# A change to a kernel

A Trainium2 kernel in raw Bass. Each change is traced through the code before it is run; then its result is given, and at the end why.

## The kernel

This version passes the check below.

~~~python
from contextlib import ExitStack
import numpy as np
import concourse.bass as bass
from concourse import mybir
F32 = mybir.dt.float32
F32R = mybir.dt.float32r
ALU = mybir.AluOpType
ACT = mybir.ActivationFunctionType
AX = mybir.AxisListType
C = 192
CA, CB = 128, 64
NH, HD, WS = 6, 32, 8
N = WS * WS
G, CG = 32, 6
EPS = 1e-5
NF = 94
HID = 256
ROWS = 4
STAT = 512
LOAD = 4096
HALF = 3 * C // 2
BIAS_ROWS = (64, 96)
NLOAD = 3
def fourier():
    n = np.arange(WS)
    rows, cols = np.meshgrid(n, n, indexing="ij")
    forward, inverse = [], []
    scale = HD ** -0.5 / N
    for u in range(WS):
        for v in range(WS):
            if (-u % WS, -v % WS) < (u, v):
                continue
            theta = (2 * np.pi / WS * ((u * rows + v * cols) % WS)).ravel()
            c, s = np.cos(theta), np.sin(theta)
            if (-u % WS, -v % WS) == (u, v):
                forward.append(np.round(c))
                inverse.append(scale * np.round(c))
            else:
                forward += [c, -s, c - s]
                inverse += [2 * scale * (c + s), 2 * scale * (s - c), -2 * scale * s]
    return np.array(forward).T, np.array(inverse)
def constants(B):
    forward, inverse = fourier()
    coords = np.stack(np.meshgrid(np.arange(WS), np.arange(WS), indexing="ij")).reshape(2, -1)
    rp = (coords[:, :, None] - coords[:, None, :]).astype(np.float32)
    rp = np.sign(rp) * np.log1p(np.abs(rp))
    channel, group = np.arange(C), np.arange(min(B * G, 128))
    return {
        "fwd": np.tile(forward, (2, 1)),
        "inv": inverse,
        "rp": rp.transpose(0, 2, 1).reshape(2, N * N),
        "ident": np.eye(128),
        "spread": group[:, None] % G == np.concatenate([channel, channel[CA:]])[None] // CG,
        "image": group[:, None] // G == np.arange(len(group) // G)[None],
        "mates": (channel[:, None] // CG == channel[None] // CG) / CG,
    }
def program(nc, x, out, w):
    B, _, H, W = x.shape
    assert W == 128 and H % 16 == 0 and H // ROWS % 4 == 0
    NP = H * W // 128
    SPAIRS = W // 16
    UN = 2 * SPAIRS
    NB = NP // UN
    LAST = 4
    PW = W + 2
    NCH = H // ROWS
    CE = ROWS * W
    TG = min(B * G, 128)
    NT = B * G // TG
    NIMG = TG // G
    GS = CG * H * W
    NL = GS // LOAD
    assert NL % NLOAD == 0
    with ExitStack() as ctx:
        def sb(name, shape, dtype=F32):
            return ctx.enter_context(nc.sbuf_tensor(name, shape, dtype))
        def ps(name, banks):
            return ctx.enter_context(nc.psum_tensor(name, [128, 512 * banks], F32))
        def sem(name):
            return ctx.enter_context(nc.semaphore(name))
        plane = (H + 2) * PW
        x1 = sb("x1", [128, max(2 * plane, 3 * N * N + NLOAD * LOAD + GS // STAT * 6 + 768)])
        x1a = x1[:, 0:plane].rearrange("p (r c) -> p r c", c=PW)
        x1b = x1[0:CB, plane:2 * plane].rearrange("p (r c) -> p r c", c=PW)
        xs = sb("xs", [128, 2, 2, WS * W])
        wq = sb("wq", [128, 2, 3 * C])
        wnh, wnl = sb("wnh", [128, 2, 3 * C], F32R), sb("wnl", [128, 2, 3 * C], F32R)
        wp = sb("wp", [128, 2, C])
        wm = sb("wm", [128, 2, C])
        mn = sb("mn", [128, 2, C])
        qkvb = sb("qkvb_row", [1, 3 * C])
        shared = sb("shared", [128, 2688])
        at = [0]
        def share(*dims):
            n = int(np.prod(dims))
            at[0] += n
            a = shared[:, at[0] - n:at[0]]
            if len(dims) == 1:
                return a
            names = "abcd"[:len(dims)]
            return a.rearrange(f"p ({' '.join(names)}) -> p {' '.join(names)}", **dict(zip(names, dims)))
        probs = share(2, NH, N)
        probsT = share(3, 2, N)
        qh, prod = share(2, C)[0:NF], share(3, 2, 2, HD)[0:NF]
        bn1 = share(2, 2 * NCH, 6)
        wn = shared[:, 0:6 * C].rearrange("p (t n) -> p t n", t=2)
        negmean = shared[:, 6 * C:6 * C + 256].rearrange("p (t n) -> p t n", t=2)
        biasrow = shared[:, 6 * C + 256:9 * C + 256]
        assert max(at[0], 9 * C + 256) <= 2688
        diag = shared[:, 0:4 * (ROWS + 1) * (W + 1)].rearrange("p (t k r c) -> p t k r c", t=2, k=2, c=W + 1)
        pb, mb, mc = sb("pb", [128, 2]), sb("mb", [128, 2]), sb("mc", [128, 2])
        fwdh, fwdl = sb("fwdh", [128, NF], F32R), sb("fwdl", [128, NF], F32R)
        inv = sb("inv_sb", [NF, N])
        ident, ones = sb("ident_sb", [128, 128]), sb("ones", [128, 128])
        spread, image = sb("spread_sb", [TG, 256]), sb("image_sb", [TG, NIMG])
        mates = sb("mates_sb", [128, 2, C])
        posb = sb("posb", [128, NH, N])
        gst, gsel = sb("gst", [TG, 8]), sb("gsel", [TG, 2, NIMG])
        st0 = sb("st0", [128, 2, 2, B + 1])
        sm = sb("sm", [128, 8, 2])
        xh, xl, xhl = (sb(name, [128, 2, 128], F32R) for name in ("xh", "xl", "xhl"))
        xhb = sb("xhb", [128, 2, 128], F32R)
        vt = sb("vt", [N, 2, 3, 2, 2, HD])
        vbd = sb("vbd", [128, 4, 2, 3, 64])
        vT = sb("vT", [128, 3, 2, N])
        obd = sb("obd", [128, 3, 2, N])
        yT = sb("yT", [128, 256])
        qk = sb("qk", [128, 2, 2 * C], F32R)
        smax, ssum, srec = sb("smax", [128, 2, NH]), sb("ssum", [128, 2, NH]), sb("srec", [128, 2, NH])
        rp = x1[0:2, 0:N * N]
        tail = 3 * N * N + NLOAD * LOAD + GS // STAT * 6
        fwd, mb1 = x1[:, tail:tail + NF], x1[:, tail + NF:tail + NF + 2]
        mw2 = x1[:, tail + NF + 2:][:, 0:2 * NH].rearrange("p (t h) -> p t h", t=2)
        mw1, mb2 = x1[0:2, tail + 128:tail + 128 + HID], x1[0:1, tail + 128 + HID:tail + 128 + HID + N * NH]
        hid = x1[:, N * N:3 * N * N].rearrange("p (t n) -> p t n", t=2)
        ld = x1[0:TG, 3 * N * N:3 * N * N + NLOAD * LOAD].rearrange("p (k n) -> p k n", k=NLOAD)
        bn0 = x1[0:TG, 3 * N * N + NLOAD * LOAD:][:, 0:GS // STAT * 6].rearrange("p (k n) -> p k n", n=6)
        def z(t, k):
            return xs[0:CA if t == 0 else CB, t, 0, k * CE:(k + 1) * CE]
        def x1_under(k):
            return xs[CB:128, 1, 0, k * CE:(k + 1) * CE]
        def res(t, k):
            return xs[0:CA if t == 0 else CB, t, 1, k * CE:(k + 1) * CE]
        b_q, b_t, b_o, b_s, b_p = ps("b_q", 2), ps("b_t", 2), ps("b_o", 1), ps("b_s", 2), ps("b_p", 1)
        half = [b_q[:, 0:HALF], b_q[:, 512:512 + HALF]]
        b_v = b_q[:, 512:1024]
        b_r = b_s[:, 512:1024]
        const_in = sem("const_in")
        z_free = sem("z_free")
        ld_in = [sem(f"ld_in{k}") for k in range(NLOAD)]
        strip_in = [sem(f"strip_in{k}") for k in range(2)]
        out_sent = [sem(f"out_sent{k}") for k in range(2)]
        sbuf_zero, hid_mm, hid_relu, pos_mm = map(sem, ("sbuf_zero", "hid_mm", "hid_relu", "pos_mm"))
        ld_read, gsel_done, spread_mm, spread_out = map(sem, ("ld_read", "gsel_done", "spread_mm", "spread_out"))
        dve_chain, var_done, sqrt_done = map(sem, ("dve_chain", "var_done", "sqrt_done"))
        norm0_w, bias_mm, bias_done = map(sem, ("norm0_w", "bias_mm", "bias_done"))
        border_w, mc_done, st_mean, st_dev, norm1_w, mean_mm, dev_mm, mbias_mm = map(sem, (
            "border_w", "mc_done", "st_mean", "st_dev", "norm1_w", "mean_mm", "dev_mm", "mbias_mm"))
        qkv_mm, t_mm, vT_mm, s_mm, pT_mm, y_mm, proj_mm, o_mm = map(sem, (
            "qkv_mm", "t_mm", "vT_mm", "s_mm", "pT_mm", "y_mm", "proj_mm", "o_mm"))
        v1_out, v_out, lo_out, prod_done, s_out, max_done, sum_done, rec_done, x1_done = map(sem, (
            "v1_out", "v_out", "lo_out", "prod_done", "s_out", "max_done", "sum_done", "rec_done", "x1_done"))
        (hi_out, xh_done, xl_done, xhl_done, qh_out, vT_out, exp_done, pT_out, yT_out, oT_out, vbd_act,
         vbd_dve) = map(sem, (
            "hi_out", "xh_done", "xl_done", "xhl_done", "qh_out", "vT_out", "exp_done", "pT_out", "yT_out", "oT_out",
            "vbd_act", "vbd_dve"))
        sub_done, norm_done = map(sem, ("sub_done", "norm_done"))
        diag_done, nb_done, z_done, under_done, merge_mm, fin_a, fin_b = map(sem, (
            "diag_done", "nb_done", "z_done", "under_done", "merge_mm", "fin_a", "fin_b"))
        loads = [
            (wq[:, 0], w["wqkvT"][0:CA]), (wq[0:CB, 1], w["wqkvT"][CA:C]),
            (wq[CB:128, 1], w["wqkvT"][CA:C]),
            (wp[:, 0], w["projT"][0:CA]), (wp[0:CB, 1], w["projT"][CA:C]),
            (wm[:, 0], w["mergeT"][0:CA]), (wm[0:CB, 1], w["mergeT"][CA:C]),
            (mates[:, 0], w["mates"][0:CA]), (mates[0:CB, 1], w["mates"][CA:C]),
            (pb[:, 0:1], w["projb"][0:CA]), (pb[0:CB, 1:2], w["projb"][CA:C]),
            (mb[:, 0:1], w["mergeb"][0:CA]), (mb[0:CB, 1:2], w["mergeb"][CA:C]),
            (qkvb[:, :], w["qkvb"]), (fwd, w["fwd"]),
            (inv[:, :], w["inv"]), (ident[:, :], w["ident"]), (spread[:, :], w["spread"]),
            (image[:, :], w["image"]), (rp, w["rp"]), (mw1, w["w1"]), (mb1, w["b1"]),
            (mw2, w["w2"].rearrange("(t p) h -> p t h", p=128)), (mb2, w["b2"]),
        ]
        def pair_loop(eng, b, stages, last=LAST):
            for j in range(UN):
                stages(j, b * NP + j, 0, lambda lag, j=j: lag <= j)
            with eng.Fori(1, NB) as d:
                for j in range(UN):
                    stages(j, b * NP + d * UN + j, d * 2, lambda lag: True)
            for j in range(last):
                stages(j, b * NP + NP + j, 2 * NB, lambda lag, j=j: lag > j)
        def ahead(early, first, late):
            def all_three(j, g, s, on):
                early(j - 1, g - 1, s, lambda lag: on(lag + 1))
                if on(0):
                    first(j, g, s, on)
                late(j - 1, g - 1, s, lambda lag: on(lag + 1))
            return all_three
        def chunk_loop(eng, b, stages):
            for q in range(4):
                stages(q % 2, b * NCH + q, q, q < 2)
            with eng.Fori(1, NCH // 4) as d:
                for q in range(4):
                    stages(q % 2, b * NCH + d * 4 + q, d * 4 + q, False)
        def pixels(t, k, c):
            return xs[0:CA if t == 0 else CB, t, k, :].rearrange("p (r w c) -> p w r c", r=WS, c=WS)[:, c:c + 2]
        block = ctx.enter_context(nc.Block())
        @block.sync
        def _(sp):
            for dst, src in loads:
                sp.dma_start(dst, src).then_inc(const_in, 16)
            xg = x.rearrange("b (g c) h w -> (b g) (c h w)", g=G)
            for t in range(NT):
                for c in range(NL):
                    n = t * NL + c
                    if n >= NLOAD:
                        sp.wait_ge(ld_read, n - NLOAD + 1)
                    sp.dma_start(ld[:, n % NLOAD, :], xg[t * TG:(t + 1) * TG, c * LOAD:(c + 1) * LOAD]
                                 ).then_inc(ld_in[n % NLOAD], 16)
            for k in range(2):
                sp.sem_inc(out_sent[k], 1)
            def strip(b, s, k):
                rows = bass.ds(s * WS, WS)
                sp.dma_start(xs[:, 0, k, :].rearrange("p (r c) -> p r c", c=W), x[b, 0:CA, rows, :]
                             ).then_inc(strip_in[k], 16)
                sp.dma_start(xs[0:CB, 1, k, :].rearrange("p (r c) -> p r c", c=W), x[b, CA:C, rows, :]
                             ).then_inc(strip_in[k], 16)
            with sp.Fori(0, B) as b:
                sp.wait_ge(z_free, b + 1)
                strip(b, 0, 0)
                for k in range(2):
                    sp.wait_ge(out_sent[k], b * (16 * NCH) + 1)
                strip(b, 1, 1)
                with sp.Fori(1, NB) as d:
                    for k in range(2):
                        sp.wait_ge(x1_done, b * NP + d * UN + ((k + 1) * SPAIRS - UN))
                        strip(b, d * 2 + k, k)
                def send(k, n, q, first):
                    rows = bass.ds(q * ROWS, ROWS)
                    sp.wait_ge(fin_a, n + 1)
                    sp.dma_start(out[b, 0:CA, rows, :], res(0, k).rearrange("p (r c) -> p r c", c=W)
                                 ).then_inc(out_sent[k], 16)
                    sp.wait_ge(fin_b, n + 1)
                    sp.dma_start(out[b, CA:C, rows, :], res(1, k).rearrange("p (r c) -> p r c", c=W)
                                 ).then_inc(out_sent[k], 16)
                chunk_loop(sp, b, send)
            for k in range(2):
                sp.wait_ge(out_sent[k], B * 16 * NCH + 1)
        @block.tensor
        def _(pe):
            mm = nc.tensor.matmul
            pe.wait_ge(const_in, 16 * len(loads))
            pe.wait_ge(sbuf_zero, 1)
            for k in range(N * N // 512):
                for t in range(2):
                    if k:
                        pe.wait_ge(hid_relu, 2 * k + t - 1)
                    mm(b_t[:, t * 512:(t + 1) * 512], mw1[:, t * 128:(t + 1) * 128],
                       rp[:, k * 512:(k + 1) * 512], start=True, stop=True).then_inc(hid_mm, 1)
            pe.wait_ge(hid_relu, 2 * (N * N // 512))
            for m in range(N):
                for t in range(2):
                    for side in range(2):
                        mm(b_q[side * N:(side + 1) * N, m * NH:(m + 1) * NH], hid[:, t, m * N:(m + 1) * N],
                           mw2[:, t, :], start=(m == 0 and t == 0), stop=False, skip_group_check=True)
            mm(b_q[:, 0:N * NH], ones[0:1, :], mb2, start=False, stop=True,
               skip_group_check=True).then_inc(pos_mm, 1)
            for t in range(NT):
                pe.wait_ge(gsel_done, t + 1)
                rhs = gsel[:, :, :].rearrange("p s i -> p (s i)")
                if t:
                    pe.wait_ge(spread_out, t)
                mm(b_v[:, 0:2 * NIMG], spread[:, 0:CA], rhs, start=True, stop=True)
                mm(b_v[:, 64:64 + 2 * NIMG], spread[:, CA:256], rhs, start=True, stop=True).then_inc(spread_mm, 1)
            def bias(b):
                pe.wait_ge(norm0_w, b + 1)
                for o, lo in zip(half, (0, HALF)):
                    m = mm(o, ones[0:1, :], qkvb[:, lo:lo + HALF], start=True, stop=False)
                    if lo == 0:
                        m.then_inc(z_free, 1)
                    mm(o, negmean[:, 0, :], wn[:, 0, lo:lo + HALF], start=False, stop=False)
                    last = mm(o, negmean[0:CB, 1, :], wn[0:CB, 1, lo:lo + HALF], start=False, stop=True)
                last.then_inc(bias_mm, 1)
            bias(0)
            with pe.Fori(0, B) as b:
                pe.wait_ge(bias_done, b + 1)
                def stages(j, g, s, on):
                    if on(3):
                        pe.wait_ge(norm_done, g - 2)
                        if on(4):
                            pe.wait_ge(yT_out, g - 3)
                        for t in range(3):
                            last = nc.tensor.transpose(
                                b_p[:, t * 128:(t + 1) * 128],
                                probs[:, (j - 3) % 2, 2 * t:2 * t + 2, :].rearrange("p h m -> p (h m)"), ident[:, :])
                        last.then_inc(pT_mm, 1)
                    if on(0):
                        pe.wait_ge(xh_done, g + 1)
                        e = j % 2
                        products = [(xh[:, e, :], wnh, 0), (xh[:, e, :], wnl, 0), (xhb[:, e, :], wnh, 1),
                                    (xl[:, e, :], wnh, 0), (xhl[:, e, :], wnl, 1)]
                        for o, lo in zip(half, (0, HALF)):
                            if lo and on(1):
                                pe.wait_ge(vT_out, g)
                            for n, (xx, ww, t) in enumerate(products):
                                if not lo and n == 3:
                                    pe.wait_ge(xl_done, g + 1)
                                    pe.wait_ge(xhl_done, g + 1)
                                last = mm(o, xx, ww[:, t, lo:lo + HALF], start=(n == 0), stop=(n == 4))
                        last.then_inc(qkv_mm, 1)
                    if on(4):
                        pe.wait_ge(yT_out, g - 3)
                        if on(5):
                            pe.wait_ge(x1_done, g - 4)
                        ya = yT[:, 0:128].rearrange("p (w r c) -> p r w c", w=2, c=WS)
                        yb = yT[0:CB, 128:256].rearrange("p (w r c) -> p r w c", w=2, c=WS)
                        mm(b_r[:, 0:128], wp[:, 0, 0:CA], ya, start=True, stop=False)
                        mm(b_r[:, 0:128], wp[0:CB, 1, 0:CA], yb, start=False, stop=True)
                        mm(b_r[0:CB, 128:256], wp[:, 0, CA:C], ya, start=True, stop=False)
                        mm(b_r[0:CB, 128:256], wp[0:CB, 1, CA:C], yb, start=False, stop=True).then_inc(proj_mm, 1)
                    if on(1):
                        pe.wait_ge(prod_done, g * 2)
                        if on(2):
                            pe.wait_ge(oT_out, g - 1)
                        for t in range(3):
                            last = mm(b_o[:, t * N:(t + 1) * N],
                                      prod[:, t, :, :, :].rearrange("p h w d -> p (h w d)"), inv[:, :],
                                      start=True, stop=True)
                        last.then_inc(o_mm, 1)
                    if on(0):
                        for win in range(2):
                            pe.wait_ge(lo_out, g * 2 + win + 1)
                            if win and not on(1):
                                pe.wait_ge(v_out, g + 1)
                            o = b_t[0:NF, win * 512:win * 512 + 2 * C]
                            mm(o, fwdh[:, :], qk[:, win, :], start=True, stop=False)
                            mm(o, fwdl[:, :], qk[:, win, :], start=False, stop=True).then_inc(t_mm, 1)
                    if on(3):
                        pe.wait_ge(pT_out, g - 2)
                        pe.wait_ge(vbd_act, g - 2)
                        pe.wait_ge(vbd_dve, g - 2)
                        for t in range(3):
                            p, c = (t % 2) * 64, (t // 2) * 128
                            for win in range(2):
                                last = mm(b_p[p:p + 64, c + win * N:c + (win + 1) * N], vbd[:, (j - 3) % 4, win, t, :],
                                          probsT[:, t, win, :], start=True, stop=True)
                        last.then_inc(y_mm, 1)
                    if on(1):
                        pe.wait_ge(vT_out, g)
                        pe.wait_ge(oT_out, g)
                        if on(2):
                            pe.wait_ge(s_out, g - 1)
                        if on(0):
                            pe.wait_ge(v_out, g + 1)
                        for t in range(3):
                            last = mm(b_s[:, t * 128:(t + 1) * 128], obd[:, t, :, :].rearrange("p w n -> p (w n)"),
                                      vT[:, t, :, :].rearrange("p h m -> p (h m)"), start=True, stop=True)
                        last.then_inc(s_mm, 1)
                    if on(0):
                        for t in range(3):
                            last = nc.tensor.transpose(
                                b_v[:, HALF + t * N:HALF + (t + 1) * N],
                                vt[:, j % 2, t, :, :, :].rearrange("p h w d -> p (h w d)"), ident[0:N, 0:N])
                        last.then_inc(vT_mm, 1)
                pair_loop(pe, b, stages)
                def channels(weights, field, width):
                    rhs = sm[:, field:field + width, :]
                    mm(b_v[:, 0:width], weights[:, 0, 0:CA], rhs[:, :, 0], start=True, stop=False)
                    mm(b_v[:, 0:width], weights[0:CB, 1, 0:CA], rhs[0:CB, :, 1], start=False, stop=True)
                    mm(b_v[0:CB, 64:64 + width], weights[:, 0, CA:C], rhs[:, :, 0], start=True, stop=False)
                    return mm(b_v[0:CB, 64:64 + width], weights[0:CB, 1, CA:C], rhs[0:CB, :, 1], start=False, stop=True)
                pe.wait_ge(st_mean, b + 1)
                channels(mates, 0, 2).then_inc(mean_mm, 1)
                pe.wait_ge(st_dev, b + 1)
                channels(mates, 4, 1).then_inc(dev_mm, 1)
                pe.wait_ge(norm1_w, b + 1)
                channels(mn, 2, 1).then_inc(mbias_mm, 1)
                def merge(k, n, q, first):
                    pe.wait_ge(z_done, n + 1)
                    pe.wait_ge(under_done, n + 1)
                    if not first:
                        pe.wait_ge(fin_a, n - 1)
                        pe.wait_ge(fin_b, n - 1)
                    mm(b_t[:, k * 512:k * 512 + CE], mn[:, 0, 0:CA], z(0, k), start=True, stop=False)
                    mm(b_t[:, k * 512:k * 512 + CE], mn[0:CB, 1, 0:CA], z(1, k), start=False, stop=True)
                    mm(b_s[0:CB, k * 512:k * 512 + CE], mn[:, 0, CA:C], z(0, k), start=True, stop=False)
                    mm(b_s[0:CB, k * 512:k * 512 + CE], mn[:, 1, CA:C], xs[:, 1, 0, k * CE:(k + 1) * CE],
                       start=False, stop=True).then_inc(merge_mm, 1)
                chunk_loop(pe, b, merge)
                bias(b + 1)
        @block.vector
        def _(dve):
            V = nc.vector
            chain = [0, 0]
            def link(ins):
                chain[1] += 1
                ins.then_inc(dve_chain, 1)
                dve.wait_ge(dve_chain, chain[0] + chain[1])
            def rstd(var, sd, r, t, wait):
                link(V.tensor_scalar(var, var, EPS, None, ALU.add))
                V.tensor_copy(t, var).then_inc(var_done, 1)
                dve.wait_ge(sqrt_done, wait)
                link(V.reciprocal(r, sd))
                link(V.tensor_tensor(t, var, r, ALU.mult))
                link(V.tensor_tensor(t, t, r, ALU.mult))
                link(V.tensor_scalar(t, t, -0.5, 1.5, ALU.mult, ALU.add))
                link(V.tensor_tensor(r, r, t, ALU.mult))
            dve.wait_ge(const_in, 16 * len(loads))
            dve.wait_ge(sbuf_zero, 1)
            V.tensor_copy(mn[CB:128, 1, CA:C], ident[CB:128, CB:128])
            link(V.tensor_copy(fwdh[:, :], fwd))
            V.tensor_tensor(fwdl[:, :], fwd, fwdh[:, :].bitcast(F32), ALU.subtract)
            V.tensor_scalar(wnh[CB:128, 1, :], ones[CB:128, 0:1].broadcast_to([CB, 3 * C]), 0.0, None, ALU.mult)
            for e in range(2):
                last = V.tensor_scalar(xhb[CB:128, e, :], ones[CB:128, :], 0.0, None, ALU.mult)
            link(last)
            for e in range(2):
                for row in BIAS_ROWS:
                    last = V.tensor_copy(xhb[row:row + 1, e, :], ones[row:row + 1, :])
            link(last)
            for t in range(NT):
                for c in range(NL):
                    n = t * NL + c
                    dve.wait_ge(ld_in[n % NLOAD], 16 * (n // NLOAD + 1))
                    for i in range(LOAD // STAT):
                        last = V.bn_stats(bn0[:, c * (LOAD // STAT) + i, :], ld[:, n % NLOAD, i * STAT:(i + 1) * STAT])
                    last.then_inc(ld_read, 1)
                dve.wait_ge(ld_read, (t + 1) * NL)
                link(V.bn_aggr(gst[:, 0:2], bn0[:, :, :].rearrange("p k n -> p (k n)")))
                rstd(gst[:, 1:2], gst[:, 2:3], gst[:, 3:4], gst[:, 4:5], t + 1)
                V.tensor_scalar(gsel[:, 0, :], image[:, :], gst[:, 0:1], None, ALU.mult)
                V.tensor_scalar(gsel[:, 1, :], image[:, :], gst[:, 3:4], None, ALU.mult).then_inc(gsel_done, 1)
                dve.wait_ge(spread_mm, t + 1)
                to = st0[:, :, :, t * NIMG:(t + 1) * NIMG]
                V.tensor_copy(to[:, 0], b_v[:, 0:2 * NIMG].rearrange("p (s i) -> p s i", s=2))
                link(V.tensor_copy(to[:, 1], b_v[:, 64:64 + 2 * NIMG].rearrange("p (s i) -> p s i", s=2)))
                if t + 1 < NT:
                    V.tensor_copy(gst[:, 7:8], gst[:, 0:1]).then_inc(spread_out, 1)
            dve.wait_ge(pos_mm, 1)
            link(V.tensor_copy(posb[:, :, :], b_q[:, 0:N * NH].rearrange("p (m h) -> p h m", h=NH)))
            def weights(b):
                for t in range(2):
                    last = V.tensor_scalar(wn[:, t, :], wq[:, t, :], st0[:, t, 1, bass.ds(b, 1)], None, ALU.mult)
                link(last)
                V.tensor_copy(wnh[:, 0, :], wn[:, 0, :])
                V.tensor_copy(wnh[0:CB, 1, :], wn[0:CB, 1, :])
                link(V.tensor_copy(wnl[CB:128, 1, :], wn[CB:128, 1, :]))
                V.tensor_tensor(wnl[:, 0, :], wn[:, 0, :], wnh[:, 0, :].bitcast(F32), ALU.subtract)
                V.tensor_tensor(wnl[0:CB, 1, :], wn[0:CB, 1, :], wnh[0:CB, 1, :].bitcast(F32), ALU.subtract)
                for t in range(2):
                    last = V.tensor_scalar(negmean[:, t, :], ones[:, :], st0[:, t, 0, bass.ds(b, 1)], -1.0,
                                           ALU.mult, ALU.mult)
                last.then_inc(norm0_w, 1)
            def bias(b):
                dve.wait_ge(bias_mm, b + 1)
                first, second = (slice(row, row + 1) for row in BIAS_ROWS)
                halves = "p (k c) -> p k c"
                V.tensor_copy(wnh[first, 1, :].rearrange(halves, k=2), b_q[first].rearrange(halves, k=2)[:, :, 0:HALF])
                link(V.tensor_copy(biasrow[second].bitcast(F32R).rearrange(halves, k=2),
                                   b_q[second].rearrange(halves, k=2)[:, :, 0:HALF]))
                link(V.tensor_tensor(wnh[second, 1, :].rearrange(halves, k=2),
                                     b_q[second].rearrange(halves, k=2)[:, :, 0:HALF],
                                     biasrow[second].rearrange(halves, k=2), ALU.subtract))
                V.tensor_copy(biasrow[0:1, 0:1], ones[0:1, 0:1]).then_inc(bias_done, 1)
            weights(0)
            bias(0)
            chained = chain[1]
            with dve.Fori(0, B) as b:
                PER_IMAGE = 17
                chain[0], chain[1] = b * PER_IMAGE, chained
                def tokens(win):
                    return slice(win * N, (win + 1) * N)
                def stages(j, g, s, on):
                    if on(0):
                        vv = vt[:, j % 2, :, :, :, :]
                        def values(win):
                            return V.tensor_copy(
                                vv[:, :, :, win, :].rearrange("p t h d -> p (t h) d")
                                .rearrange("p (k x) d -> p k x d", k=2),
                                b_q[tokens(win)].rearrange("p (k c) -> p k c", k=2)[:, :, C:HALF]
                                .rearrange("p k (x d) -> p k x d", d=HD))
                        def rest(win):
                            dve.wait_ge(hi_out, g * 2 + win + 1)
                            V.tensor_tensor(qk[tokens(1 - win), win, :].rearrange("p (k c) -> p k c", k=2),
                                            b_q[tokens(win)].rearrange("p (k c) -> p k c", k=2)[:, :, 0:C],
                                            qk[tokens(win), win, :].bitcast(F32).rearrange("p (k c) -> p k c", k=2),
                                            ALU.subtract).then_inc(lo_out, 1)
                        dve.wait_ge(qkv_mm, g + 1)
                        values(1).then_inc(v1_out, 1)
                        rest(0)
                        rest(1)
                    if on(2):
                        dve.wait_ge(exp_done, g - 1)
                        V.tensor_reduce(ssum[:, j % 2, :], probs[:, j % 2, :, :], AX.X, ALU.add
                                        ).then_inc(sum_done, 1)
                    if on(0):
                        values(0).then_inc(v_out, 1)
                    if on(2):
                        dve.wait_ge(sum_done, g - 1)
                        V.reciprocal(srec[:, j % 2, :], ssum[:, j % 2, :]).then_inc(rec_done, 1)
                    if on(4):
                        i = j - 4
                        row, col, k = (s + i // SPAIRS) * WS + 1, (i % SPAIRS) * 16, (i % UN) // SPAIRS
                        dve.wait_ge(proj_mm, g - 3)
                        for t, n, xt in ((0, CA, x1a), (1, CB, x1b)):
                            last = V.scalar_tensor_tensor(
                                out=xt[:, bass.ds(row, WS), col + 1:col + 17],
                                in0=b_r[0:n, t * 128:(t + 1) * 128].rearrange("p (r c) -> p r c", c=16),
                                scalar=pb[0:n, t:t + 1],
                                in1=xs[0:n, t, k, :].rearrange("p (r c) -> p r c", c=W)[:, :, col:col + 16],
                                op0=ALU.add, op1=ALU.add)
                        last.then_inc(x1_done, 1)
                    final = not on(0) and j == 3
                    for part in range(8):
                        i = j - 4 if final else j - 4 - part
                        if i % SPAIRS == SPAIRS - 1 and on(j - i):
                            if part == 0:
                                dve.wait_ge(x1_done, g - 3)
                            t, q = part // 4, part % 4
                            n, xt = ((CA, x1a), (CB, x1b))[t]
                            strip = s + i // SPAIRS
                            V.bn_stats(bn1[0:n, t, bass.ds(strip * 4 + q, 1), :],
                                       xt[:, bass.ds(strip * WS + q * 2 + 1, 2), 1:W + 1])
                def late(j, g, s, on):
                    if on(1):
                        pr = probs[:, (j - 1) % 2, :, :]
                        dve.wait_ge(s_mm, g)
                        V.tensor_tensor(pr, b_s[:, 0:NH * N].rearrange("p (h m) -> p h m", m=N), posb[:, :, :],
                                        ALU.add).then_inc(s_out, 1)
                    if on(0):
                        dve.wait_ge(v_out, g + 1)
                        V.tensor_copy(vbd[0:N, j % 4, :, :, 0:HD],
                                      vt[:, j % 2, :, 0, :, :].rearrange("p t w d -> p w t d")).then_inc(vbd_dve, 1)
                    if on(1):
                        dve.wait_ge(s_out, g)
                        V.tensor_reduce(smax[:, (j - 1) % 2, :], pr, AX.X, ALU.max).then_inc(max_done, 1)
                    if on(0):
                        for win in range(2):
                            dve.wait_ge(qh_out, g * 2 + win + 1)
                            V.tensor_tensor(prod[:, :, :, win, :].rearrange("p t h d -> p (t h) d"),
                                            qh[:, win, :].rearrange("p (h d) -> p h d", d=HD),
                                            b_t[0:NF, win * 512 + C:win * 512 + 2 * C]
                                            .rearrange("p (h d) -> p h d", d=HD), ALU.mult).then_inc(prod_done, 1)
                def second_part(j, g, s, on):
                    k, c = j // SPAIRS, (j % SPAIRS) * 2
                    dve.wait_ge(xh_done, g + 1)
                    V.tensor_tensor(xhl[CB:128, j % 2, :].rearrange("p (w r c) -> p w r c", w=2, c=WS),
                                    pixels(1, k, c),
                                    xhl[0:CB, j % 2, :].bitcast(F32).rearrange("p (w r c) -> p w r c", w=2, c=WS),
                                    ALU.subtract).then_inc(xhl_done, 1)
                pair_loop(dve, b, ahead(stages, second_part, late), LAST + 1)
                link(V.memset(sm[:, 7, :], 0.0))
                V.memset(sm[:, 6, :], 0.0)
                for t, n in ((0, CA), (1, CB)):
                    last = V.bn_aggr(sm[0:n, 0:2, t], bn1[0:n, t, :, :].rearrange("p k n -> p (k n)"))
                last.then_inc(st_mean, 1)
                dve.wait_ge(mean_mm, b + 1)
                V.tensor_copy(sm[:, 2:4, 0], b_v[:, 0:2])
                link(V.tensor_copy(sm[0:CB, 2:4, 1], b_v[0:CB, 64:66]))
                link(V.tensor_tensor(sm[:, 4, :], sm[:, 0, :], sm[:, 2, :], ALU.subtract))
                V.tensor_tensor(sm[:, 4, :], sm[:, 4, :], sm[:, 4, :], ALU.mult).then_inc(st_dev, 1)
                for t, n, xt in ((0, CA, x1a), (1, CB, x1b)):
                    for edge in (0, PW - 1):
                        V.tensor_scalar(xt[:, :, edge], ones[0:n, 0:1].broadcast_to([n, H + 2]), sm[0:n, 2, t:t + 1],
                                        None, ALU.mult)
                    for edge in (0, H + 1):
                        last = V.tensor_scalar(xt[:, edge, 1:PW - 1], ones[0:n, 0:1].broadcast_to([n, W]),
                                               sm[0:n, 2, t:t + 1], None, ALU.mult)
                last.then_inc(border_w, 1)
                dve.wait_ge(dev_mm, b + 1)
                link(V.tensor_tensor(sm[:, 5, 0:1], b_v[:, 0:1], sm[:, 3, 0:1], ALU.add))
                link(V.tensor_tensor(sm[0:CB, 5, 1:2], b_v[0:CB, 64:65], sm[0:CB, 3, 1:2], ALU.add))
                rstd(sm[:, 5, :], sm[:, 6, :], sm[:, 7, :], sm[:, 4, :], b + NT + 1)
                for t, n in ((0, CA), (1, CB)):
                    last = V.tensor_scalar(mn[0:n, t, :], wm[0:n, t, :], sm[0:n, 7, t:t + 1], None, ALU.mult)
                last.then_inc(norm1_w, 1)
                def neighbours(k, n, q):
                    dve.wait_ge(diag_done, n + 1)
                    for t, m in ((0, CA), (1, CB)):
                        dg = diag[0:m, t, k, :, :]
                        last = V.tensor_tensor(z(t, k).rearrange("p (r c) -> p r c", c=W), dg[:, 0:ROWS, 0:W],
                                               dg[:, 1:, 1:], ALU.add)
                    last.then_inc(nb_done, 1)
                def stencil(k, n, q):
                    dve.wait_ge(nb_done, n + 1)
                    for t, xt in ((0, x1a), (1, x1b)):
                        zz = z(t, k).rearrange("p (r c) -> p r c", c=W)
                        last = V.scalar_tensor_tensor(out=zz, in0=xt[:, bass.ds(q * ROWS + 1, ROWS), 1:W + 1], scalar=5.0,
                                                      in1=zz, op0=ALU.mult, op1=ALU.subtract)
                    last.then_inc(z_done, 1)
                def result(k, n, q):
                    dve.wait_ge(merge_mm, n + 1)
                    if not (isinstance(q, int) and q < 2):
                        dve.wait_ge(out_sent[k], n * 16 - k * 16 + 1)
                    V.scalar_tensor_tensor(
                        out=res(0, k).rearrange("p (r c) -> p r c", c=W),
                        in0=b_t[:, k * 512:k * 512 + CE].rearrange("p (r c) -> p r c", c=W),
                        scalar=mc[:, 0:1], in1=x1a[:, bass.ds(q * ROWS + 1, ROWS), 1:W + 1],
                        op0=ALU.add, op1=ALU.add).then_inc(fin_a, 1)
                n0 = b * NCH
                for k in range(2):
                    neighbours(k, n0 + k, k)
                    stencil(k, n0 + k, k)
                dve.wait_ge(mbias_mm, b + 1)
                link(V.tensor_tensor(mc[:, 0:1], mb[:, 0:1], b_v[:, 0:1], ALU.subtract))
                link(V.tensor_tensor(mc[0:CB, 1:2], mb[0:CB, 1:2], b_v[0:CB, 64:65], ALU.subtract))
                V.tensor_copy(sm[:, 4, :], mc[:, :]).then_inc(mc_done, 1)
                for k in range(2):
                    dve.wait_ge(merge_mm, n0 + k + 1)
                    neighbours(k, n0 + 2 + k, 2 + k)
                    result(k, n0 + k, k)
                    stencil(k, n0 + 2 + k, 2 + k)
                with dve.Fori(0, NCH // 4 - 1) as d:
                    for k in range(4):
                        n, q = n0 + d * 4 + (k + 2), d * 4 + (k + 2)
                        dve.wait_ge(merge_mm, n + 1)
                        neighbours(k % 2, n + 2, q + 2)
                        result(k % 2, n, q)
                        stencil(k % 2, n + 2, q + 2)
                weights(b + 1)
                for k in range(2):
                    result(k, n0 + NCH - 2 + k, NCH - 2 + k)
                bias(b + 1)
                assert chain[1] - chained == PER_IMAGE
        @block.scalar
        def _(act):
            A = nc.scalar
            def copy(o, i):
                return A.activation(o, i, ACT.Copy)
            for k in range(N * N // 512):
                for t in range(2):
                    act.wait_ge(hid_mm, 2 * k + t + 1)
                    A.activation(hid[:, t, k * 512:(k + 1) * 512], b_t[:, t * 512:(t + 1) * 512], ACT.Relu,
                                 bias=mb1[:, t:t + 1]).then_inc(hid_relu, 1)
            for t in range(NT):
                act.wait_ge(var_done, t + 1)
                A.activation(gst[:, 2:3], gst[:, 1:2], ACT.Sqrt).then_inc(sqrt_done, 1)
            act.wait_ge(sbuf_zero, 1)
            with act.Fori(0, B) as b:
                def first_part(j, g, s, on):
                    k, c = j // SPAIRS, (j % SPAIRS) * 2
                    if j % SPAIRS == 0:
                        act.wait_ge(strip_in[k], b * (NB * 32) + s * 16 + 32)
                    if on(2):
                        act.wait_ge(qkv_mm, g - 1)
                    for t, o in ((0, xh), (1, xhb), (1, xhl)):
                        last = copy(o[0:CA if t == 0 else CB, j % 2, :].rearrange("p (w r c) -> p w r c", w=2, c=WS),
                                    pixels(t, k, c))
                    last.then_inc(xh_done, 1)
                def stages(j, g, s, on):
                    if on(3):
                        act.wait_ge(pT_mm, g - 2)
                        copy(probsT[:, :, :, :].rearrange("p t w n -> p (t w n)"), b_p[:, 0:NH * N]).then_inc(pT_out, 1)
                    if on(0):
                        act.wait_ge(qkv_mm, g + 1)
                        for win in range(2):
                            if win:
                                act.wait_ge(v1_out, g + 1)
                            rows = slice(win * N, (win + 1) * N)
                            copy(qk[rows, win, :].rearrange("p (k c) -> p k c", k=2),
                                 b_q[rows].rearrange("p (k c) -> p k c", k=2)[:, :, 0:C]).then_inc(hi_out, 1)
                    if on(2):
                        act.wait_ge(sub_done, g - 1)
                        pr = probs[:, j % 2, :, :].rearrange("p h m -> p (h m)")
                        A.activation(pr, pr, ACT.Exp).then_inc(exp_done, 1)
                    if on(1):
                        act.wait_ge(o_mm, g)
                        for p in range(0, 128, HD):
                            last = copy(obd[p:p + HD, :, p // HD % 2, :],
                                        b_o[p:p + HD, 0:3 * N].rearrange("p (t n) -> p t n", n=N))
                        last.then_inc(oT_out, 1)
                def late(j, g, s, on):
                    if on(3):
                        act.wait_ge(y_mm, g - 2)
                        copy(yT[:, :], b_p[:, 0:256]).then_inc(yT_out, 1)
                    if on(0):
                        for win in range(2):
                            act.wait_ge(t_mm, g * 2 + win + 1)
                            copy(qh[:, win, :], b_t[0:NF, win * 512:win * 512 + C]).then_inc(qh_out, 1)
                    if on(0):
                        act.wait_ge(vT_mm, g + 1)
                        for h in range(2):
                            rows = slice(h * 64, h * 64 + 64)
                            last = copy(vT[rows, :, h, :],
                                        b_v[rows, HALF:HALF + 3 * N].rearrange("p (t m) -> p t m", m=N))
                        last.then_inc(vT_out, 1)
                        act.wait_ge(v_out, g + 1)
                        copy(vbd[N:128, j % 4, :, :, HD:], vt[:, j % 2, :, 1, :, :].rearrange("p t w d -> p w t d")
                             ).then_inc(vbd_act, 1)
                pair_loop(act, b, ahead(stages, first_part, late), LAST + 1)
                act.wait_ge(var_done, b + NT + 1)
                A.activation(sm[:, 6, :], sm[:, 5, :], ACT.Sqrt).then_inc(sqrt_done, 1)
                def under(k, n, q):
                    copy(x1_under(k).rearrange("p (r c) -> p r c", c=W), x1b[:, bass.ds(q * ROWS + 1, ROWS), 1:W + 1]
                         ).then_inc(under_done, 1)
                def result(k, n, q):
                    if not (isinstance(q, int) and q < 2):
                        act.wait_ge(out_sent[k], n * 16 - k * 16 + 1)
                    A.activation(res(1, k), b_s[0:CB, k * 512:k * 512 + CE], ACT.Identity, bias=mc[0:CB, 1:2]
                                 ).then_inc(fin_b, 1)
                n0 = b * NCH
                for k in range(2):
                    under(k, n0 + k, k)
                act.wait_ge(mc_done, b + 1)
                for k in range(2):
                    act.wait_ge(merge_mm, n0 + k + 1)
                    under(k, n0 + 2 + k, 2 + k)
                    result(k, n0 + k, k)
                with act.Fori(0, NCH // 4 - 1) as d:
                    for k in range(4):
                        n, q = n0 + d * 4 + (k + 2), d * 4 + (k + 2)
                        act.wait_ge(merge_mm, n + 1)
                        under(k % 2, n + 2, q + 2)
                        result(k % 2, n, q)
                for k in range(2):
                    act.wait_ge(merge_mm, n0 + NCH - 1 + k)
                    result(k, n0 + NCH - 2 + k, NCH - 2 + k)
        @block.gpsimd
        def _(pool):
            P = nc.gpsimd
            pool.wait_ge(const_in, 16 * len(loads))
            P.memset(ones[:, :], 1.0)
            P.memset(obd[:, :, :, :], 0.0)
            P.memset(vT[:, :, :, :], 0.0)
            P.memset(st0[:, :, :, :], 0.0)
            P.memset(mc[:, :], 0.0)
            P.memset(sm[:, :, :], 0.0)
            P.memset(vbd[:, :, :, :, :], 0.0).then_inc(sbuf_zero, 1)
            with pool.Fori(0, B) as b:
                def stages(j, g, s, on):
                    if on(2):
                        pr = probs[:, j % 2, :, :]
                        pool.wait_ge(max_done, g - 1)
                        P.tensor_tensor(pr, pr, smax[:, j % 2, :].unsqueeze(2).broadcast_to([128, NH, N]),
                                        ALU.subtract).then_inc(sub_done, 1)
                        pool.wait_ge(rec_done, g - 1)
                        P.tensor_tensor(pr, pr, srec[:, j % 2, :].unsqueeze(2).broadcast_to([128, NH, N]),
                                        ALU.mult).then_inc(norm_done, 1)
                def second_part(j, g, s, on):
                    k, c = j // SPAIRS, (j % SPAIRS) * 2
                    pool.wait_ge(xh_done, g + 1)
                    P.tensor_tensor(xl[:, j % 2, :].rearrange("p (w r c) -> p w r c", w=2, c=WS), pixels(0, k, c),
                                    xh[:, j % 2, :].bitcast(F32).rearrange("p (w r c) -> p w r c", w=2, c=WS),
                                    ALU.subtract).then_inc(xl_done, 1)
                pair_loop(pool, b, ahead(stages, second_part, lambda *a: None), LAST + 1)
                pool.wait_ge(border_w, b + 1)
                def diagonals(k, n, q, first):
                    if not first:
                        pool.wait_ge(nb_done, n - 1)
                    for t, m, xt in ((0, CA, x1a), (1, CB, x1b)):
                        last = P.tensor_tensor(diag[0:m, t, k, :, :], xt[:, bass.ds(q * ROWS + 1, ROWS + 1), 0:W + 1],
                                               xt[:, bass.ds(q * ROWS, ROWS + 1), 1:W + 2], ALU.add)
                    last.then_inc(diag_done, 1)
                chunk_loop(pool, b, diagonals)
def halves(qk, v):
    return np.concatenate([qk[:C], v[:C // 2], qk[C:], v[C // 2:]])
def kernel(**inputs):
    import concourse.bacc as bacc
    from concourse.bass_utils import run_bass_kernel_spmd
    a = {k: np.asarray(v) for k, v in inputs.items()}
    x = a["x"]
    arrays = {
        "x": x,
        "wqkvT": np.ascontiguousarray(halves(a["L0_conv_QK_w"], a["L0_conv_V_w"]).T),
        "qkvb": halves(a["L0_conv_QK_b"], a["L0_conv_V_b"])[None],
        "projT": np.ascontiguousarray(a["L0_conv_proj_w"].T),
        "projb": a["L0_conv_proj_b"][:, None],
        "mergeT": np.ascontiguousarray(a["L1_conv_merge_w"][:, :, 0, 0].T),
        "mergeb": a["L1_conv_merge_b"][:, None],
        "w1": a["L0_conv_meta_w1"],
        "b1": np.ascontiguousarray(a["L0_conv_meta_b1"].reshape(-1, 128).T),
        "w2": a["L0_conv_meta_w2"],
        "b2": np.tile(a["L0_conv_meta_b2"], N)[None],
    }
    for name, value in constants(x.shape[0]).items():
        arrays[name] = np.ascontiguousarray(value, dtype=np.float32)
    nc = bacc.Bacc("TRN2", target_bir_lowering=False, num_devices=1)
    w = {name: nc.dram_tensor("in_" + name, value.shape, F32, kind="ExternalInput").ap()
         for name, value in arrays.items()}
    out = nc.dram_tensor("out", x.shape, F32, kind="ExternalOutput").ap()
    program(nc, w["x"], out, w)
    r = run_bass_kernel_spmd(nc, [{"in_" + name: value for name, value in arrays.items()}], core_ids=[0])
    return r.results[0]["out"]
~~~

## The check

Each version is built for the chip and then run in the instruction-level simulator with its race detector on. The run must end, and the outputs must be finite and agree with the reference within bounds. A version can fail by a data race, a semaphore race, a deadlock, NaN or inf, wrong values, a read of memory that it has not written, or a refusal by the build. The simulator fills memory that was never written with NaN and refuses most reads of bytes that still belong to an earlier tile.

## Change 1, to the kernel above

~~~diff
--- before.py
+++ after.py
@@ -85,9 +85,9 @@
         xs = sb("xs", [128, 2, 2, WS * W])
         wq = sb("wq", [128, 2, 3 * C])
         wnh, wnl = sb("wnh", [128, 2, 3 * C], F32R), sb("wnl", [128, 2, 3 * C], F32R)
-        wp = sb("wp", [128, 2, C])
+        wp = sb("wp", [128, 2, 256])
         wm = sb("wm", [128, 2, C])
-        mn = sb("mn", [128, 2, C])
+        mn = sb("mn", [128, 2, 256])
         qkvb = sb("qkvb_row", [1, 3 * C])
         shared = sb("shared", [128, 2688])
         at = [0]
@@ -170,7 +170,7 @@
         loads = [
             (wq[:, 0], w["wqkvT"][0:CA]), (wq[0:CB, 1], w["wqkvT"][CA:C]),
             (wq[CB:128, 1], w["wqkvT"][CA:C]),
-            (wp[:, 0], w["projT"][0:CA]), (wp[0:CB, 1], w["projT"][CA:C]),
+            (wp[:, 0, 0:C], w["projT"][0:CA]), (wp[0:CB, 1, 0:C], w["projT"][CA:C]),
             (wm[:, 0], w["mergeT"][0:CA]), (wm[0:CB, 1], w["mergeT"][CA:C]),
             (mates[:, 0], w["mates"][0:CA]), (mates[0:CB, 1], w["mates"][CA:C]),
             (pb[:, 0:1], w["projb"][0:CA]), (pb[0:CB, 1:2], w["projb"][CA:C]),
@@ -312,11 +312,11 @@
                         if on(5):
                             pe.wait_ge(x1_done, g - 4)
                         ya = yT[:, 0:128].rearrange("p (w r c) -> p r w c", w=2, c=WS)
-                        yb = yT[0:CB, 128:256].rearrange("p (w r c) -> p r w c", w=2, c=WS)
+                        yb = yT[:, 128:256].rearrange("p (w r c) -> p r w c", w=2, c=WS)
                         mm(b_r[:, 0:128], wp[:, 0, 0:CA], ya, start=True, stop=False)
-                        mm(b_r[:, 0:128], wp[0:CB, 1, 0:CA], yb, start=False, stop=True)
-                        mm(b_r[0:CB, 128:256], wp[:, 0, CA:C], ya, start=True, stop=False)
-                        mm(b_r[0:CB, 128:256], wp[0:CB, 1, CA:C], yb, start=False, stop=True).then_inc(proj_mm, 1)
+                        mm(b_r[:, 0:128], wp[:, 1, 0:CA], yb, start=False, stop=True)
+                        mm(b_r[:, 128:256], wp[:, 0, CA:256], ya, start=True, stop=False)
+                        mm(b_r[:, 128:256], wp[:, 1, CA:256], yb, start=False, stop=True).then_inc(proj_mm, 1)
                     if on(1):
                         pe.wait_ge(prod_done, g * 2)
                         if on(2):
@@ -380,11 +380,11 @@
                     if not first:
                         pe.wait_ge(fin_a, n - 1)
                         pe.wait_ge(fin_b, n - 1)
+                    zb = xs[:, 1, 0, k * CE:(k + 1) * CE]
                     mm(b_t[:, k * 512:k * 512 + CE], mn[:, 0, 0:CA], z(0, k), start=True, stop=False)
-                    mm(b_t[:, k * 512:k * 512 + CE], mn[0:CB, 1, 0:CA], z(1, k), start=False, stop=True)
-                    mm(b_s[0:CB, k * 512:k * 512 + CE], mn[:, 0, CA:C], z(0, k), start=True, stop=False)
-                    mm(b_s[0:CB, k * 512:k * 512 + CE], mn[:, 1, CA:C], xs[:, 1, 0, k * CE:(k + 1) * CE],
-                       start=False, stop=True).then_inc(merge_mm, 1)
+                    mm(b_t[:, k * 512:k * 512 + CE], mn[:, 1, 0:CA], zb, start=False, stop=True)
+                    mm(b_s[:, k * 512:k * 512 + CE], mn[:, 0, CA:256], z(0, k), start=True, stop=False)
+                    mm(b_s[:, k * 512:k * 512 + CE], mn[:, 1, CA:256], zb, start=False, stop=True).then_inc(merge_mm, 1)
                 chunk_loop(pe, b, merge)
                 bias(b + 1)
         @block.vector
@@ -407,6 +407,12 @@
             dve.wait_ge(const_in, 16 * len(loads))
             dve.wait_ge(sbuf_zero, 1)
             V.tensor_copy(mn[CB:128, 1, CA:C], ident[CB:128, CB:128])
+            V.memset(wp[:, 0, C:256], 0.0)
+            V.memset(wp[0:CB, 1, C:256], 0.0)
+            V.memset(wp[CB:128, 1, :], 0.0)
+            V.memset(mn[:, 0, C:256], 0.0)
+            V.memset(mn[:, 1, C:256], 0.0)
+            V.memset(mn[CB:128, 1, 0:CA], 0.0)
             link(V.tensor_copy(fwdh[:, :], fwd))
             V.tensor_tensor(fwdl[:, :], fwd, fwdh[:, :].bitcast(F32), ALU.subtract)
             V.tensor_scalar(wnh[CB:128, 1, :], ones[CB:128, 0:1].broadcast_to([CB, 3 * C]), 0.0, None, ALU.mult)
@@ -571,7 +577,7 @@
                 link(V.tensor_tensor(sm[0:CB, 5, 1:2], b_v[0:CB, 64:65], sm[0:CB, 3, 1:2], ALU.add))
                 rstd(sm[:, 5, :], sm[:, 6, :], sm[:, 7, :], sm[:, 4, :], b + NT + 1)
                 for t, n in ((0, CA), (1, CB)):
-                    last = V.tensor_scalar(mn[0:n, t, :], wm[0:n, t, :], sm[0:n, 7, t:t + 1], None, ALU.mult)
+                    last = V.tensor_scalar(mn[0:n, t, 0:C], wm[0:n, t, :], sm[0:n, 7, t:t + 1], None, ALU.mult)
                 last.then_inc(norm1_w, 1)
                 def neighbours(k, n, q):
                     dve.wait_ge(diag_done, n + 1)
~~~

### Trace

1. The diff, hunk by hunk.
   - `wp` and `mn` grow from [128, 2, 192] to [128, 2, 256] in SBUF.
   - The DMAs into `wp` now name columns `0:C`.
   - In the projection, `yb` takes all 128 partitions of `yT[:, 128:256]`. Weights become `wp[:, 1, ...]` and `wp[:, t, CA:256]`, and the output becomes `b_r[:, 128:256]`.
   - In `merge`, `zb` covers all partitions of `xs[:, 1, 0, ...]`. Weights become `mn[:, 1, ...]` and `mn[:, t, CA:256]`, and the output becomes `b_s[:, k * 512:k * 512 + CE]`.
   - Six DVE memsets zero parts of `wp` and `mn`.
   - The `mn` scaling writes `mn[0:n, t, 0:C]`.
   - No semaphore or increment changes.

2. Does SBUF still hold everything? Growth is 2 × 2 × 64 floats, or 1024 bytes per partition. The sum in floats, with H = 128 as a trial size:
   - x1: plane is 130 × 130 = 16900, so 33800. The other max argument is 12288 + 12288 + 1152 + 768 = 26496.
   - xs 4096, wq 1152, wnh and wnl 2304, wp 512, wm 384, mn 512, qkvb 576, shared 2688: 12224.
   - pb, mb, mc 6, fwdh and fwdl 188, inv 64, ident and ones 256, spread 256, image at most 4, mates 384, posb 384: 1542.
   - gst 8, gsel at most 8, st0 20 at B = 4, sm 16, the four xh-like buffers 1024, vt 768, vbd 1536, vT 384, obd 384, yT 256, qk 768, the three softmax buffers 36: 5208.
   
   The total is 52774 floats, or 211096 bytes. The Trainium skill's SBUF page gives about 208 KiB usable, or about 212,800 bytes. That leaves about 1,700 bytes. Rounding the dozen small tensors to 32 bytes costs a couple of hundred bytes. H = 144 would add 16640 bytes and not fit even before the change, so 128 is the largest such size. It fits, with a thin margin.

3. Who writes each byte of the widened `wp`?
   - t = 0: columns 0:192 come from the DMA on 128 rows, and 192:256 from `V.memset(wp[:, 0, C:256], 0.0)`.
   - t = 1, rows 0:64: DMA for 0:192, memset for 192:256.
   - t = 1, rows 64:128: `V.memset(wp[CB:128, 1, :], 0.0)` covers all 256.
   
   The memsets and the DMAs touch disjoint bytes, and DVE waits for `const_in` at 16 × 24 first. Coverage is complete.

4. Who writes `mn`?
   - t = 0: 0:192 by the scaling on 128 rows, 192:256 by memset.
   - t = 1, rows 0:64: 0:192 by scaling, 192:256 by `mn[:, 1, C:256]`.
   - t = 1, rows 64:128: 0:128 zero by memset, 128:192 by the identity copy, 192:256 zero.
   
   Does a memset wipe the identity? `mn[CB:128, 1, 0:CA]` ends at 128 and `mn[:, 1, C:256]` starts at 192, so the identity at 128:192 survives. Later images rewrite only `mn[0:n, t, 0:C]`, so zeros and identity persist. `channels(mn, 2, 1)` still names `0:CB` and `CA:C`.

5. Are the memsets ordered before PE reads them? They are followed on DVE by `link(V.tensor_copy(fwdh...))`, many more linked operations, and finally `last.then_inc(norm0_w, 1)`. PE's `bias(0)` waits `norm0_w` ≥ 1 before the pair loop, so the first projection at j = 4 and the first merge come later. The skill describes the Vector queue as strict FIFO, with a held-back pipeline between operations, and the memsets are hundreds of DVE operations older than that increment. No DVE instruction reads a memset region soon after. The DVE-side operands are plain fp32 SBUF writes starting at partitions 0 or 64, with no SBUF tensor input. This ordering holds.

6. Zero weights erase only finite data, so what lies in `yT[64:128, 128:256]`? ACT executes `copy(yT[:, :], b_p[:, 0:256])`, which writes those bytes. Their source is `b_p[64:128, 128:256]`. The y matmuls use (p, c) = (0, 0), (64, 0), (0, 128), so they never write this corner. For the same pair, the transposes with t = 1 write `b_p[:, 128:256]` on all 128 partitions, from normalised probabilities between 0 and 1. A y matmul's start flag clears bits, not data. At j = 4, the first trip, pair 0 has already passed its transposes at j = 3. A middle trip is the same. In the drain, j = 3 with lag 4 uses values from the preceding transposes. The corner is always finite, and 0 times it is 0. PE waits `yT_out` ≥ g − 3 before reading, which also covers the upper half because it is one copy.

7. Does the wider projection output disturb anything? `b_r` is the second bank of `b_s`. The groups run in sequence: columns 0:128 finish, then the group at 128:256 starts and clears the bank's bits, leaving the finished data alone. The additional rows 64:128 are read by nobody, since DVE reads `b_r[0:n, ...]` with n = 64 for t = 1. Is there a bank conflict in the upper quadrants? The first group already writes all four quadrants of this bank under `pe.wait_ge(x1_done, g - 4)`, and scores use the first bank only. No reader overlaps.

8. In merge, `zb` rows 64:128 are `x1_under(k)`, written by ACT's `under`. PE waits `under_done` ≥ n + 1 and `z_done` ≥ n + 1 before the whole set, so the earlier second matmul is guarded. For n = 0 and 1, under 0 and 1 are issued up front; for n = 2 ACT waits `merge_mm` ≥ 1 before rewriting slot 0. The increment is on the last matmul, and the skill says matmuls complete in program order. Reuse is safe, including the new read. Values: `b_t` gains zero times finite x1, unchanged. `b_s[0:64]` keeps the same product plus identity.

9. `b_s[64:128]` in merge comes from columns 192:256, all zero. Bank 0's upper rows were last read by DVE for `s_out`, and bank 1's by the `x1_done` operations; both precede `z_done` on DVE. For n ≥ 2, `fin_a` and `fin_b` at n − 1 protect the bank. The last merge is read by `result` on rows 0:64, and the next image's scores follow bias and `bias_done`, after the final DVE results; the first score matmul also waits `oT_out`, issued by ACT after its last results. Nothing is left open.

10. Matmul shapes: K = 128, M = 128, N = 128 or 512, with an output of at most one 2 KiB bank. Lhs columns `CA:256` are 128 wide and the output has 128 partitions. These are legal and match.

11. Weighing: no fault was met. The riskiest new access is the read of `yT[64:128, 128:256]`, closed by the full-width `copy(yT[:, :], b_p[:, 0:256])` over transposed probabilities. The remaining doubt is the SBUF margin of under 2 KiB. The forecast is a pass.

Verdict before the run: it passes the check (chance of passing: 90 in 100).

### Result

The version passed the check.

## Why change 1 passed

A near version failed with a data race:

~~~text
RaceCondition: Serialization hazard (Pool instruction with Q7 core 4 writing SBUF partitions 64-79 then Pool instruction with Q7 core 0 writing SBUF partitions 64-79): the earlier instruction is Pool instruction #6 and engine Pool is only synchronized with Pool instructions through #4 when the current instruction issues; two Q7 cores both reading, or both writing, the same 16 SBUF partitions at the same time can corrupt data and hang the Pool engine (seen on trn2 hardware). Make the Pool engine wait for the earlier instruction's completion before it issues the current one.
Earlier instruction:
I-6804 :  PL Memset out=[dt.float32@wp_set+192:[[512, 128], [1, 64]]] mode=Const constant=0 
[cut]
~~~

From that version to this one:

~~~diff
--- before.py
+++ after.py
@@ -408,4 +408,10 @@
             dve.wait_ge(sbuf_zero, 1)
             V.tensor_copy(mn[CB:128, 1, CA:C], ident[CB:128, CB:128])
+            V.memset(wp[:, 0, C:256], 0.0)
+            V.memset(wp[0:CB, 1, C:256], 0.0)
+            V.memset(wp[CB:128, 1, :], 0.0)
+            V.memset(mn[:, 0, C:256], 0.0)
+            V.memset(mn[:, 1, C:256], 0.0)
+            V.memset(mn[CB:128, 1, 0:CA], 0.0)
             link(V.tensor_copy(fwdh[:, :], fwd))
             V.tensor_tensor(fwdl[:, :], fwd, fwdh[:, :].bitcast(F32), ALU.subtract)
@@ -720,10 +726,4 @@
             pool.wait_ge(const_in, 16 * len(loads))
             P.memset(ones[:, :], 1.0)
-            P.memset(wp[:, 0, C:256], 0.0)
-            P.memset(wp[0:CB, 1, C:256], 0.0)
-            P.memset(wp[CB:128, 1, :], 0.0)
-            P.memset(mn[:, 0, C:256], 0.0)
-            P.memset(mn[:, 1, C:256], 0.0)
-            P.memset(mn[CB:128, 1, 0:CA], 0.0)
             P.memset(obd[:, :, :, :], 0.0)
             P.memset(vT[:, :, :, :], 0.0)
~~~

The padding of `wp` and `mn` is safe because the zeroing is complete, early enough and issued by the Vector engine. The easiest place to break is `V.memset(wp[CB:128, 1, :], 0.0)`, whose output starts at partition 64.

The near version issued the same six memsets on Pool. There `P.memset(wp[:, 0, C:256], 0.0)` starts at partition 0, so core 4 writes partitions 64-79. The message names it as the earlier instruction, `wp_set+192` over 128 partitions. The later one is likely `P.memset(wp[CB:128, 1, :], 0.0)`: it starts at 64, so core 0 writes 64-79. No Pool wait lay between them. Different columns do not help. The rule, two Q7 cores writing the same 16 partitions at once, comes from the message. The Trainium skill's GPSIMD page agrees that consecutive Pool instructions are no barrier between cores.

Here the remaining Pool memsets all cover `[:, ...]` from partition 0, so each partition keeps its core. On DVE the six memsets write bytes disjoint from the weight DMAs and the identity copy. PE reaches them only after `last.then_inc(norm0_w, 1)`.

The other new inputs are written as well: `copy(yT[:, :], b_p[:, 0:256])` fills the corner of `yT`, and `pe.wait_ge(under_done, n + 1)` guards the upper rows of `zb`.

On a chip. No chip run of this version is shown, and a pass in the simulator leaves that open.

The trace in hindsight. The forecast was right. Steps 3 to 5 decided it: every padded byte has a writer, the identity at columns 128:192 survives, and the memsets precede `norm0_w` on DVE. Steps 6 and 8 close the zero-weight reads of `yT[64:128, 128:256]` and of the upper rows of `xs`. The sum in step 2 recounts to 52774 floats, or 211096 bytes, but it rests on a trial size, H = 128 and B = 4, since the shapes are not printed. The pass settles that the tested size fits, and that the finite corner of `yT` is accepted. The trace did note starts at partitions 0 or 64, but did not say that this mix is harmless on DVE and a hazard on Pool.

To carry over. When padding is zeroed by several back-to-back memsets, check which engine issues them: on Pool, two that reach the same partitions from different start partitions need a wait between them, even when their columns are disjoint.
